# Staging buffers for storing the new node rows at the end of round 0, and the place of the extras store in round 1's lane-fetch stream

A Trainium2 kernel in raw Bass, reviewed for correctness before it was run.

## The reference

~~~python
import numpy as np
import jax
import jax.numpy as jnp
def _softmax(x, axis=-1):
    return jax.nn.softmax(x, axis=axis)
def _gelu(x):
    return jax.nn.gelu(x, approximate=True)
def _silu(x):
    return jax.nn.silu(x)
def _sigmoid(x):
    return jax.nn.sigmoid(x)
def _layernorm(x, axis=-1, eps=1e-05):
    m = jnp.mean(x, axis=axis, keepdims=True)
    v = jnp.var(x, axis=axis, keepdims=True)
    return (x - m) / jnp.sqrt(v + eps)
def _scatter_add(tgt, idx, src, axis=0):
    return tgt.at[idx].add(src)
def _segment_sum(src, seg, n):
    return jax.ops.segment_sum(src, seg, n)
kernel_name = 'mk_gnn_preln_d1_gnn_r8_5211be'
def setup_inputs(seed: int=0):
    np.random.seed(seed)
    _w = jnp.asarray
    def _rec_inputs():
        import jax
        import jax.numpy as jnp
        _gk = jax.random.key(seed)
        x = -0.000202 + 1 * jax.random.normal(jax.random.fold_in(_gk, 1), (12500, 64), jnp.float32)
        src = jax.random.randint(jax.random.fold_in(_gk, 2), (400000,), 0, 12500, jnp.int32)
        dst = jax.random.randint(jax.random.fold_in(_gk, 3), (400000,), 0, 12500, jnp.int32)
        _o = jnp.argsort(dst, stable=True)
        src = src[_o]
        dst = dst[_o]
        edge_weight1 = 9.9816e-05 + 0.999782 * jax.random.normal(jax.random.fold_in(_gk, 12), (400000, 1), jnp.float32)
        return (x, src, dst, edge_weight1)
    x, src, dst, edge_weight1 = _rec_inputs()
    def _L0_gnn_setup():
        import jax, jax.numpy as jnp
        import numpy as np
        N = 12500
        E = 156250
        H = 64
        T = 2
        def _gru_cell(inp, h, Wih, bih, Whh, bhh):
            gi = inp @ Wih.T + bih
            gh = h @ Whh.T + bhh
            i_r, i_z, i_n = jnp.split(gi, 3, axis=1)
            h_r, h_z, h_n = jnp.split(gh, 3, axis=1)
            r = jax.nn.sigmoid(i_r + h_r)
            z = jax.nn.sigmoid(i_z + h_z)
            n = jnp.tanh(i_n + r * h_n)
            return (1.0 - z) * n + z * h
        key = jax.random.key(seed)
        ks = jax.random.split(key, 10)
        s = 0.1
        return {'x': jax.random.normal(ks[0], (N, H), dtype=jnp.float32), 'edge_index': jax.random.randint(ks[1], (2, E), 0, N, dtype=jnp.int64), 'edge_attr': jax.random.normal(ks[2], (E, 1), dtype=jnp.float32), 'msg_W': jax.random.normal(ks[3], (T, H, 2 * H + 1), dtype=jnp.float32) * s, 'msg_b': jax.random.normal(ks[4], (T, H), dtype=jnp.float32) * s, 'gru_Wih': jax.random.normal(ks[5], (T, 3 * H, H), dtype=jnp.float32) * s, 'gru_bih': jax.random.normal(ks[6], (T, 3 * H), dtype=jnp.float32) * s, 'gru_Whh': jax.random.normal(ks[7], (T, 3 * H, H), dtype=jnp.float32) * s, 'gru_bhh': jax.random.normal(ks[8], (T, 3 * H), dtype=jnp.float32) * s}
    _L0_gnn_all = _L0_gnn_setup()
    _L0_gnn_in = {k: v for k, v in _L0_gnn_all.items() if k in ('msg_W', 'msg_b', 'gru_Wih', 'gru_bih', 'gru_Whh', 'gru_bhh')}
    del _L0_gnn_all
    return {'x': x, 'src': src, 'dst': dst, 'edge_weight1': edge_weight1, 'L0_gnn_msg_W': _L0_gnn_in['msg_W'], 'L0_gnn_msg_b': _L0_gnn_in['msg_b'], 'L0_gnn_gru_Wih': _L0_gnn_in['gru_Wih'], 'L0_gnn_gru_bih': _L0_gnn_in['gru_bih'], 'L0_gnn_gru_Whh': _L0_gnn_in['gru_Whh'], 'L0_gnn_gru_bhh': _L0_gnn_in['gru_bhh']}
def reference(x, src, dst, edge_weight1, L0_gnn_msg_W, L0_gnn_msg_b, L0_gnn_gru_Wih, L0_gnn_gru_bih, L0_gnn_gru_Whh, L0_gnn_gru_bhh):
    import jax
    import jax.numpy as jnp
    def _L0_gnn_ref(x, edge_index, edge_attr, msg_W, msg_b, gru_Wih, gru_bih, gru_Whh, gru_bhh):
        import jax, jax.numpy as jnp
        import numpy as np
        N = 12500
        E = 156250
        H = 64
        T = 2
        def _gru_cell(inp, h, Wih, bih, Whh, bhh):
            gi = inp @ Wih.T + bih
            gh = h @ Whh.T + bhh
            i_r, i_z, i_n = jnp.split(gi, 3, axis=1)
            h_r, h_z, h_n = jnp.split(gh, 3, axis=1)
            r = jax.nn.sigmoid(i_r + h_r)
            z = jax.nn.sigmoid(i_z + h_z)
            n = jnp.tanh(i_n + r * h_n)
            return (1.0 - z) * n + z * h
        row, col = (edge_index[0], edge_index[1])
        num_rounds = msg_W.shape[0]
        for t in range(num_rounds):
            src = x[row]
            dest = x[col]
            m_input = jnp.concatenate([dest, src, edge_attr], axis=1)
            messages = m_input @ msg_W[t].T + msg_b[t]
            agg = jax.ops.segment_sum(messages, row, num_segments=x.shape[0])
            x = _gru_cell(agg, x, gru_Wih[t], gru_bih[t], gru_Whh[t], gru_bhh[t])
        return x
    edge_index = jnp.stack([src, dst])
    h = jnp.maximum(_layernorm(x, axis=-1), 0.0)
    x = x + _L0_gnn_ref(h, edge_index, edge_weight1, L0_gnn_msg_W, L0_gnn_msg_b, L0_gnn_gru_Wih, L0_gnn_gru_bih, L0_gnn_gru_Whh, L0_gnn_gru_bhh)
    return x
_drawn_inputs = setup_inputs
def setup_inputs(seed=0):
    import zlib
    import numpy as np
    out = dict(_drawn_inputs(seed))
    spreads = {}
    factors = {}
    for name, (base, spread) in spreads.items():
        noise = np.random.default_rng([zlib.crc32(name.encode()), seed]).standard_normal(out[name].shape)
        drawn = base * np.exp(spread * noise) if base else spread * noise
        out[name] = jnp.asarray(drawn.astype(out[name].dtype))
    for name, factor in factors.items():
        out[name] = (out[name] * factor).astype(out[name].dtype)
    return out
~~~

## The kernel before

This version passed the check below.

Parts that the change does not touch are left out, as marked.

~~~python
import itertools
from contextlib import ExitStack
import concourse.bass as bass
from concourse import mybir
P = 128
F32 = mybir.dt.float32
F16 = mybir.dt.float16
BF16 = mybir.dt.bfloat16
I32 = mybir.dt.int32
I16 = mybir.dt.int16
U8 = mybir.dt.uint8
ALU = mybir.AluOpType
ACT = mybir.ActivationFunctionType
AX = mybir.AxisListType
EPS = 1e-5
SLOTS = 64
F16_TOP = 60000.0
LO = 2048.0
ATTR_TOP = 16.0
NOWHERE = 1.75 * 2.0 ** 127
UJ = 4
NQ = 4
TENSOR_PATH, GENERAL_PATH = 0, 1
PEELED = 4
LAG = 3
HALVES = (slice(0, 64), slice(64, 128))
# ... lines 27 to 33 left out
def wait(engine, sem, value):
    if not isinstance(value, int) or value > 0:
        engine.wait_ge(sem, value)
def past(i, n):
    return not isinstance(i, int) or i >= n
def in_pairs(engine, n, body, peeled=PEELED):
# ... lines 40 to 79 left out
def build(nc, x, src, dst, attr, msg_W, msg_b, Wih, bih, Whh, bhh, out):
    N, H = x.shape
    E = src.shape[0]
    ROUNDS = msg_W.shape[0]
    NT = -(-N // P)
    NP = NT * P
    TAIL = N - (NT - 1) * P
    ET = E // P
    C = 112
    EW = -(-E // C)
    LAST = E - (C - 1) * EW
    HELD = P - 32
    SORTED = -(-EW // 64) * 64
    FRONT = SLOTS + 1
    NB = NT // 2
    J = -(-C // 2)
    NU = -(-J // UJ)
    JP = NU * UJ
    UQ = -(-NU // NQ)
    QC = UQ * UJ * 2
    assert ROUNDS > 1 and P >= C >= NT and C > HELD and 0 < LAST <= EW and (P - C) * EW <= E and E % P == 0 and J == JP and NU % 2 == 0 and N * P < 1 << 22 and H == 64 and NT % 2 == 0 and NU > (NQ - 1) * UQ and UQ >= LAG and N >= P
    HA = H + 2
    G = 3 * H
    SKIP = float(1 << 22)
    TOP, OFF = 13, 32
    MID = 2 * (NT // 4 + 1)
    TH = MID * P
# ... lines 107 to 109 left out
    SUM_AT, TURN_AT, GATES_AT, SIGMOID_AT, TANH_AT = 3, 1, 5, 8, 3
    DEEP = 10
    def units_of(q):
        return range(q * UQ, min(q * UQ + UQ, NU))
    with ExitStack() as ctx:
# ... lines 115 to 118 left out
        def sb(name, shape, dt=F32, scope=ctx):
            return scope.enter_context(nc.sbuf_tensor(fresh(name), shape, dt))
        def ps(name, shape, dt=F32, scope=ctx):
            return scope.enter_context(nc.psum_tensor(fresh(name), shape, dt))
        def sem(name):
            return ctx.enter_context(nc.semaphore(name))
# ... lines 125 to 129 left out
        def dram(name, shape, dt=F32):
            return nc.dram_tensor(name, shape, dt, kind="Internal").ap()
# ... lines 132 to 148 left out
        begun = sem("begun")
        def plain(ins):
            return ins.wait_op(begun, 1, "sem-ge")
        zeros = sb("zeros", [P, HA])
# ... lines 153 to 189 left out
        N_CONST, N_INPUTS, N_BIASES = 9, 16 * (2 + 2 * ROUNDS), 16 * 3 * ROUNDS
# ... lines 191 to 217 left out
        EARLY = 2 * (NB // 14)
# ... lines 219 to 230 left out
        with nc.Block() as block:
# ... lines 232 to 291 left out
            def _(act):
# ... lines 293 to 309 left out
                for r in range(ROUNDS):
                    act.wait_ge(turned, r + 1)
                    nc.scalar.activation(wihT[:, r, :], ps_a[0:H, 0:G], ACT.Copy).then_inc(gate_w, 1)
                    nc.scalar.activation(w_node[0:H, r, 0:2 * H], ps_b[0:H, 0:2 * H], ACT.Copy).then_inc(gate_w, 1)
                    nc.scalar.activation(w_node[0:H, r, 3 * H:4 * H], ps_b[0:H, 2 * H:G], ACT.Copy).then_inc(gate_w, 1)
                for m in range(EARLY // 2, EARLY):
                    count_below(m)
# ... lines 317 to 370 left out
        STAGES = merge_stages(SORTED)
        LAST_STAGES = last_stages(SORTED)
        FIRST_STEPS = sum(len(stage) for stage in STAGES)
        LAST_STEP = FIRST_STEPS + sum(len(stage) for stage in LAST_STAGES[:-1])
# ... lines 375 to 471 left out
        WIDE = [n for ops, _ in stages() for n, width, _ in ops if width >= 1024]
        PER_JOB = 13
        SUMS = 4
        MEAN = SUMS - (-NT // PER_JOB)
        SQUARES = MEAN + 2
        VAR = SQUARES - (-NT // PER_JOB)
        ROOT = VAR + 2
        NORMS = ROOT + 3
        HIGH = NORMS - (-NT // 8)
        LOW = HIGH + 4
        BUSY = [*range(SUMS, MEAN), *range(SQUARES, VAR), HIGH, HIGH + 1, LOW, LOW + 1]
        COUNTING = [job for job in range(MEAN, len(WIDE)) if job not in BUSY][:NB - EARLY]
# ... lines 484 to 486 left out
        with nc.Block() as block:
# ... lines 488 to 533 left out
            def _(act):
# ... lines 535 to 553 left out
                def row_sums(tiles):
                    act.wait_ge(rows_in, 32)
                    for t in tiles:
                        nc.scalar.activation(spread_out[:, t, :], h[:, t, 0:H], ACT.Copy, accum_out=total[:, t:t + 1]).then_inc(sums_done, 1)
                def square_sums(tiles):
                    act.wait_ge(sums_done, NT)
# ... lines 560 to 563 left out
                def normed(tiles):
                    act.wait_ge(norms_ready, 3)
                    for t in tiles:
                        nc.scalar.activation(h[:, t, 0:H], h[:, t, 0:H], ACT.Relu, bias=shift[:, t:t + 1],
                                             scale=rstd[:, t:t + 1]).then_inc(sums_done, 1)
                def job_of(job):
                    half = slice(0, NT // 2) if job in (HIGH, LOW) else slice(NT // 2, NT)
# ... lines 571 to 576 left out
                    elif job in (HIGH, HIGH + 1):
                        act.wait_ge(sums_done, 3 * NT + 1)
                        nc.scalar.activation(parts[:, half, 0:H], h[:, half, 0:H], ACT.Copy).then_inc(sums_done, 1)
                    elif job in (LOW, LOW + 1):
                        act.wait_ge(norms_ready, 4)
                        nc.scalar.activation(parts[:, half, H:2 * H], rest[:, half, :], ACT.Copy, scale=LO).then_inc(low_ready, 1)
                    if job == ROOT:
                        act.wait_ge(norms_ready, 2)
# ... lines 585 to 593 left out
                for ops, moves in stages():
# ... lines 595 to 601 left out
                    for v in range(2):
                        wait(act, passed[v], 2 * steps_done)
                        wait(act, carried[v], moves_done[v])
                        for source, target in moves[v]:
                            nc.scalar.activation(target, source, ACT.Copy).then_inc(carried[v], 1)
                        moves_done[v] += len(moves[v])
                    steps_done += len(ops)
# ... lines 609 to 678 left out
        ENDS = [0, *(4 * (NT * part // (4 * 49)) for part in (16, 30, 40)), NT]
        GROUPS = [range(ENDS[a], ENDS[a + 1]) for a in range(4)]
        ROOM = max(len(g) for g in GROUPS)
# ... lines 682 to 689 left out
        lanes16 = pairs.rearrange("p n v -> p (n v)")[:, 0:NT * SLOTS // 2].bitcast(F16).rearrange("p (s k) -> p s k", s=NT)
        attr_high = room[:, 3 * ROOM * SLOTS:3 * ROOM * SLOTS + ROOM * JP // 2].bitcast(F16).rearrange("p (s j) -> p s j", s=ROOM)
        start_i = sb("start_i", [P, NB], I32, scope=spread_scope)
        own_start = sb("own_start", [P, 1], scope=spread_scope)
        edge, inside = [planes[:].rearrange("p v n -> p (v n)")[:, 2 * SORTED + k * NT:2 * SORTED + (k + 1) * NT].rearrange("p (e m) -> p e m", e=2)
                        for k in range(2)]
        assert 2 * (LAST // SLOTS - 1) > NT and 2 * NT <= 1024
        check = sb("check", [P, 6], scope=spread_scope)
        over = sb("over", [6, 4], scope=spread_scope)
        attr_two = attr_room[:].bitcast(F16)[:, 0:2 * NT * JP].rearrange("p (s j v) -> p s j v", s=NT, v=2)
        ps_src = [ps(f"ps_src{b}", [P, 512], scope=spread_scope) for b in range(2)]
        ps_attr = [ps(f"ps_attr{b}", [P, 512], scope=spread_scope) for b in range(2)]
        ps_check = ps("ps_check", [P, 512], scope=spread_scope)
        PACKS = [range(4 * k, min(4 * k + 4, NT)) for k in range(-(-NT // 4))]
# ... lines 704 to 720 left out
        with nc.Block() as block:
# ... lines 722 to 769 left out
            def _(act):
                for g, group in enumerate(GROUPS):
                    act.wait_ge(dst_ready, g + 1)
                    nc.scalar.activation(lanes16[0:C, group[0]:group[-1] + 1, :], dst_part[0:C, 0:len(group), :],
                                         ACT.Copy).then_inc(lanes_ready, 1)
                    packs = [(k, pack) for k, pack in enumerate(PACKS) if pack[0] in group]
                    for k, pack in packs:
                        act.wait_ge(src_ps, k + 1)
                        for half in range(2):
                            nc.scalar.activation(src_lane[half * SLOTS:(half + 1) * SLOTS, pack[0]:pack[-1] + 1, :],
                                                 ps_src[k % 2][0:SLOTS, 0:len(pack) * C]
                                                 .rearrange("p (s j h) -> p s j h", j=J, h=2)[:, :, :, half],
                                                 ACT.Copy).then_inc(src_kept, 1)
                    for k, pack in packs:
                        act.wait_ge(attr_ps, k + 1)
                        for half in range(2):
                            nc.scalar.activation(attr_slot[half * SLOTS:(half + 1) * SLOTS, pack[0]:pack[-1] + 1, :],
                                                 ps_attr[k % 2][0:SLOTS, 0:len(pack) * C]
                                                 .rearrange("p (s j h) -> p s j h", j=J, h=2)[:, :, :, half],
                                                 ACT.Copy).then_inc(attr_kept, 1)
            @block.vector
            def _(dve):
# ... lines 792 to 835 left out
                def split_attr(g):
# ... lines 837 to 839 left out
                    step(nc.vector.tensor_tensor(attr_slot[:, at, :], attr_slot[:, at, :], attr_high[:, 0:n, :], ALU.subtract))
                    step(nc.vector.tensor_scalar(attr_two[:, at, :, 1], attr_slot[:, at, :], LO, None, ALU.mult))
                    step(nc.vector.tensor_copy(attr_two[:, at, :, 0], attr_high[:, 0:n, :]))
                decode(0)
# ... lines 844 to 855 left out
        windows_scope = ctx.enter_context(ExitStack())
        rows_next = sb("rows_next", [P, C, 2 * H], F16, scope=windows_scope)
        rows_of = (rows_now, rows_next)
        def only(bind, path):
# ... lines 860 to 864 left out
                        program(engine)
            return bound
        def sums_round(r, scope):
            copied, scaled, turned_now = [[sb(f"{name}{b}", [P, n], scope=scope) for b in range(2)] for name, n in
                                          (("copied", H), ("scaled", H), ("turned_now", 2 * P))]
            if r == 0:
                extras = [sb(f"extras{b}", [P, H], scope=scope) for b in range(2)]
            else:
                extras_across = sb("extras_across", [P, 2 * P], scope=scope)
            rz, tn, cand = [sb(name, [P, 2, n], scope=scope) for name, n in (("rz", 2 * H), ("tn", H), ("cand", H))]
            src1 = [sb(f"src1{q}", [P, UQ * UJ // 2, P, 2], F16, scope=scope) for q in range(NQ)]
            more = r + 1 < ROUNDS
            flipped = r > 0
            ring = NU if r == 0 else 4
            width = 2 * H + 4 if r == 0 else 2 * H
            rows = sb("rows", [P, ring, UJ, width], F16, scope=scope)
            x_rows = attr_room[:, 0:NT * H].rearrange("p (t f) -> p t f", t=NT)
            if more:
                new_parts = sb("new_parts", [P, 2, 2 * H], F16, scope=scope)
                new_rest = sb("new_rest", [P, 2, H], scope=scope)
            else:
                out_rows = sb("out_rows", [P, 2, H], scope=scope)
            ps_rows = [ps(f"ps_rows{b}", [P, 512], scope=scope) for b in range(4)]
            if flipped:
                sums = [sb(f"sums{b}", [H, P], scope=scope) for b in range(2)]
            else:
                sums = [sb(f"sums{b}", [P, width], scope=scope) for b in range(2)]
                joined = [sb(f"joined{b}", [P, H], scope=scope) for b in range(2)]
            ps_sum = [ps(f"ps_sum{b}", [P, 512], scope=scope) for b in range(2)]
            ps_T = ps("ps_T2", [P, 512], scope=scope)
            ps_gates = ps("ps_gates", [P, 512], scope=scope)
            names = ("rows_zero", "dst1_ready", "src1_ready", "gathered", "rows_ready", "scattered", "sum_ready", "attr_sum",
                     "extras_zero", "extras_ready", "scaled_ready", "copied_ready", "turned", "T_ready", "gates_ready",
                     "rz_ready", "tn_ready", "cand_ready", "mixed", "h_new", "ones_ready", "joined_ready")
            (rows_zero, dst1_ready, src1_ready, gathered, rows_ready, scattered, sum_ready, attr_sum,
             extras_zero, extras_ready, scaled_ready, copied_ready, turned, T_ready, gates_ready,
             rz_ready, tn_ready, cand_ready, mixed, h_new, ones_ready, joined_ready) = [path_sem(f"{n}_{r}") if not flipped or n not in ("attr_sum", "ones_ready", "rows_zero", "extras_zero", "extras_ready") else None for n in names]
            lanes_in = lanes_in_of[r]
            extras_turned, extras_kept, extras_out, ones_in = [path_sem(f"{n}_{r}") if flipped else None
                                                               for n in ("extras_turned", "extras_kept", "extras_out", "ones_in")]
            extras_in = [path_sem(f"extras_in{r}_{b}") for b in range(2)] if flipped else None
            new_high = path_sem(f"new_high{r}") if more else None
            new_left = path_sem(f"new_left{r}") if more else None
            new_low = path_sem(f"new_low{r}") if more else None
            new_stored = path_sem(f"new_stored{r}") if more else None
            next_in = path_sem(f"next_in{r}") if more else None
            attr_put = path_sem(f"attr_put{r}") if r == 0 else None
            x_in = None if more else path_sem(f"x_in{r}")
            out_ready = None if more else path_sem(f"out_ready{r}")
            out_stored = None if more else path_sem(f"out_stored{r}")
            def fetch_lanes(engine, s):
                for q in range(NQ):
                    engine.wait_ge(dst1_ready, (s - 1) * NQ + q + 1)
                    fetch_some_lanes(engine, s, r, q)
                    if r == 0:
                        put_attr(engine, s - 1, q)
            def put_attr(engine, s, q):
                units = units_of(q)
                wait(engine, scattered, done_with(s, q))
                plain(nc.gpsimd.tensor_copy(
                    rows[:, units[0]:units[-1] + 1, :, 2 * H:2 * H + 2].rearrange("p u k v -> p (u k) v"),
                    attr_two[:, bass.ds(s, 1), units[0] * UJ:(units[-1] + 1) * UJ, :]
                    .rearrange("p o j v -> p (o j) v"))).then_inc(attr_put, 1)
            def done_with(s, q):
                return (s - 1) * NU + units_of(q)[-1] + 1
            with nc.Block() as block:
                @only(block.sync, TENSOR_PATH)
                def _(sp):
                    def fetch_extras(k, b):
                        wait(sp, gates_ready, k - 1)
                        plain(sp.dma_start(turned_now[b][H + 1:H + 3, P:2 * P],
                                           extras_dram[bass.ds(k, 1), :, :].rearrange("o v p -> (o v) p"))).then_inc(extras_in[b], 16)
                    if not more:
                        def body(s, b, half):
                            if past(s, 1):
                                fetch_lanes(sp, s)
                            if not past(s, 1):
                                sp.wait_ge(extras_kept, 1)
                                sp.dma_start(extras_dram.rearrange("t v p -> t (v p)"), extras_across[0:NT, :]).then_inc(extras_out, 16)
                                sp.wait_ge(extras_out, 16)
                                sp.wait_ge(ones_in, 4)
                            else:
                                fetch_extras(s - 1, 1 - b)
                        in_pairs(sp, NT, body, DEEP)
                        fetch_extras(NT - 1, (NT - 1) % 2)
                        for b in range(2):
                            sp.wait_ge(extras_in[b], 16 * (NT // 2))
                        return
                    with sp.Fori(0, C) as c:
                        at = sp.value_load(first[0:1, bass.ds(c, 1)], min_val=0, max_val=NP - P)
                        span = sp.value_load(spans[0:1, bass.ds(c, 1)], min_val=1, max_val=NT // 2)
                        sp.wait_ge(new_stored, 16 * span)
                        sp.dma_start(rows_of[(r + 1) % 2][:, bass.ds(c, 1), :].rearrange("p o f -> p (o f)"),
                                     parts_dram[(r + 1) % 2][bass.ds(at, P), :]).then_inc(next_in, 16)
                    sp.wait_ge(next_in, 16 * C)
                @only(block.gpsimd, TENSOR_PATH)
                def _(pool):
                    def two(t, p):
                        return t[:, bass.ds(2 * p, 2), 0:H]
                    def copy_now(k, b):
                        wait(pool, turned, k - 1)
                        plain(nc.gpsimd.tensor_copy(copied[b][:], h[:, bass.ds(k, 1), 0:H].rearrange("p o f -> p (o f)"))).then_inc(copied_ready, 1)
                    def fetch_x(p):
                        wait(pool, x_in, 16 * p)
                        if not isinstance(p, int) or p < NT // 2 - 1:
                            plain(pool.dma_start(x_rows[:, bass.ds(2 * p, 2), :],
                                                 x[bass.ds(2 * p * P, 2 * P), :].rearrange("(t q) f -> q t f", t=2))).then_inc(x_in, 16)
                            return
                        for i, n in enumerate((P, TAIL)):
                            plain(pool.dma_start(x_rows[0:n, 2 * p + i, :], x[(2 * p + i) * P:(2 * p + i) * P + n, :])).then_inc(x_in, 16)
                    def put_out(p):
                        pool.wait_ge(h_new, p + 1)
                        wait(pool, out_stored, 16 * p)
                        plain(nc.gpsimd.tensor_tensor(out_rows[:], two(x_rows, p), two(h, p), ALU.add)).then_inc(out_ready, 1)
                        pool.wait_ge(out_ready, p + 1)
                        if not isinstance(p, int) or p < NT // 2 - 1:
                            plain(pool.dma_start(out[bass.ds(2 * p * P, 2 * P), :].rearrange("(t q) f -> q t f", t=2),
                                                 out_rows[:])).then_inc(out_stored, 16)
                            return
                        for i, n in enumerate((P, TAIL)):
                            plain(pool.dma_start(out[(2 * p + i) * P:(2 * p + i) * P + n, :], out_rows[0:n, i, :])).then_inc(out_stored, 16)
                    if not more:
                        def body(s, b, half):
                            copy_now(s, b)
                            if b == 0 and past(s, 6):
                                put_out(half - 3)
                            if b == 1 and past(s, 3):
                                fetch_x(half - 1)
                        in_pairs(pool, NT, body, DEEP)
                        fetch_x(NT // 2 - 1)
                        pool.wait_ge(x_in, 16 * (NT // 2 + 1))
                        for p in range(NT // 2 - 3, NT // 2):
                            put_out(p)
                        pool.wait_ge(out_stored, 16 * (NT // 2 + 1))
                        return
                    def store_rows(p):
                        pool.wait_ge(new_low, p + 1)
                        plain(pool.dma_start(parts_dram[(r + 1) % 2][bass.ds(2 * p * P, 2 * P), :].rearrange("(t q) f -> q t f", t=2),
                                             new_parts[:])).then_inc(new_stored, 16)
                    def body(s, b, half):
                        if past(s, 1):
                            fetch_lanes(pool, s)
                        if past(s, 2):
                            copy_now(s - 2, b)
                        if b == 1 and past(s, 7):
                            store_rows(half - 3)
                    in_pairs(pool, NT, body, DEEP)
                    for q in range(NQ):
                        if r == 0:
                            put_attr(pool, NT - 1, q)
                    for k in range(NT - 2, NT):
                        copy_now(k, k % 2)
                    for p in range(NT // 2 - 3, NT // 2):
                        store_rows(p)
                @only(block.tensor, TENSOR_PATH)
                def _(te):
                    def gather(s, u, b):
# ... lines 1022 to 1053 left out
                    def turn(k, b):
# ... lines 1055 to 1058 left out
                        if flipped:
                            te.wait_ge(extras_kept, 1)
                            nc.tensor.matmul(ps_T[high, 0:P], copied[b][:], ident[:], start=True, stop=True)
                            nc.tensor.matmul(ps_T[low, 0:P], scaled[b][:], ident[:], start=True, stop=True).then_inc(turned, 1)
# ... lines 1063 to 1090 left out
                    def body(s, b, half):
                        later_tile = past(s, 1)
                        for u in range(NU):
                            gather(s, u, b)
                            if flipped and not later_tile and u == TURN_AT:
                                turn_extras()
                            if u >= LAG:
                                scatter(s, u - LAG, b)
                            elif later_tile:
                                scatter(s - 1, NU - LAG + u, 1 - b)
                            if past(s, 2) and u == TURN_AT:
                                turn(s - 2, b)
                            if past(s, 2) and u == GATES_AT:
                                gates(s - 2, b, half - 1)
                    in_pairs(te, NT, body, DEEP)
                    for u in range(NU - LAG, NU):
                        if flipped and u < NU - LAG + 2:
                            turn(NT - 2 + u - NU + LAG, u - NU + LAG)
                        scatter(NT - 1, u, (NT - 1) % 2)
                    for k in range(NT - 2, NT):
                        if not flipped:
                            turn(k, k % 2)
                        gates(k, k % 2, k // 2)
                @only(block.scalar, TENSOR_PATH)
                def _(act):
                    def take(s, u, b):
# ... lines 1117 to 1120 left out
                        nc.scalar.activation(rows[:, (u + NU * b) % ring, 0:n, 0:2 * H], cut(ps_rows[(u + NU * b) % 4][:])[:, 0:n, :],
                                             ACT.Copy).then_inc(rows_ready, 1)
                    def take_sum(k, b):
                        act.wait_ge(scattered, (k + 1) * NU)
                        wait(act, joined_ready, k - 1)
                        if flipped:
                            nc.scalar.activation(sums[b][:], ps_sum[b][P - H:P, 0:P], ACT.Copy, scale=1.0 / LO).then_inc(sum_ready, 1)
                            return
                        if r == 0:
                            wait(act, attr_sum, 2 * (k - 1))
                        nc.scalar.activation(sums[b][:], ps_sum[b][:, 0:width], ACT.Copy).then_inc(sum_ready, 1)
                    def take_turned(k, b):
                        act.wait_ge(turned, k + 1)
                        wait(act, gates_ready, k - 1)
                        n = P if flipped else 2 * P
                        nc.scalar.activation(turned_now[b][:, 0:n], ps_T[:, 0:n], ACT.Copy).then_inc(T_ready, 1)
                    def take_extras():
                        act.wait_ge(extras_turned, 1)
                        nc.scalar.activation(extras_across[0:NT, :], ps_T[0:NT, 0:2 * P], ACT.Copy).then_inc(extras_kept, 1)
                    gates_of = ps_gates[:].rearrange("p (i c) -> p i c", i=2)
                    def sigmoids(p):
                        act.wait_ge(gates_ready, 2 * p + 2)
                        wait(act, h_new, p)
                        nc.scalar.activation(rz[:], gates_of[:, :, 0:2 * H], ACT.Sigmoid).then_inc(rz_ready, 1)
                    def take_high(p):
                        act.wait_ge(h_new, p + 1)
                        wait(act, new_stored, 16 * p)
                        plain(nc.scalar.activation(new_parts[:, :, 0:H], h[:, bass.ds(2 * p, 2), 0:H], ACT.Copy)).then_inc(new_high, 1)
                    def take_low(p):
                        act.wait_ge(new_left, p + 1)
                        nc.scalar.activation(new_parts[:, :, H:2 * H], new_rest[:], ACT.Copy, scale=LO).then_inc(new_low, 1)
                    def tanhs(p):
                        act.wait_ge(tn_ready, p + 1)
                        wait(act, h_new, p)
                        nc.scalar.activation(cand[:], tn[:], ACT.Tanh).then_inc(cand_ready, 1)
                    if r == 0:
                        act.wait_ge(rows_zero, 1)
                    def body(s, b, half):
                        one_back = past(s, 1)
                        for u in range(NU):
                            take(s, u, b)
                            if flipped and not one_back and u == TURN_AT + 1:
                                take_extras()
                            if one_back and u == SUM_AT:
                                take_sum(s - 1, 1 - b)
                            if past(s, 2) and u == TURN_AT + 1:
                                take_turned(s - 2, b)
                            if b == 1 and past(s, 3) and u == SIGMOID_AT:
                                sigmoids(half - 1)
                            if b == 0 and past(s, 4) and u == TANH_AT:
                                tanhs(half - 2)
                            if more and b == 1 and past(s, 5) and u == SIGMOID_AT - 1:
                                take_high(half - 2)
                            if more and b == 0 and past(s, 6) and u == TANH_AT + 1:
                                take_low(half - 3)
                    in_pairs(act, NT, body, DEEP)
                    b = (NT - 1) % 2
                    last = NT // 2 - 1
                    if more:
                        take_low(last - 2)
                    if not flipped:
                        take_sum(NT - 1, b)
                    take_turned(NT - 2, 1 - b)
# ... lines 1184 to 1199 left out
                def _(dve):
# ... lines 1201 to 1216 left out
                    def node_sums(k, b):
                        both = edge_sums[:, bass.ds(k, 1), :].rearrange("p o f -> p (o f)")
                        if flipped:
                            wait(dve, turned, k - 1)
                            plain(nc.vector.tensor_scalar(scaled[b][:], h[:, bass.ds(k, 1), 0:H].rearrange("p o f -> p (o f)"),
                                                          both[:, 1:2], None, ALU.mult)).then_inc(scaled_ready, 1)
                            dve.wait_ge(sum_ready, k + 1)
# ... lines 1224 to 1228 left out
                        wait(dve, turned, k - 1)
                        nc.vector.scalar_tensor_tensor(out=joined[b][:], in0=sums[b][:, H:2 * H], scalar=1.0 / LO,
                                                       in1=sums[b][:, 0:H], op0=ALU.mult, op1=ALU.add).then_inc(joined_ready, 1)
                        if r == 0:
                            nc.vector.scalar_tensor_tensor(out=both[:, 0:1], in0=sums[b][:, P + 1:P + 2], scalar=1.0 / LO,
                                                           in1=sums[b][:, P:P + 1], op0=ALU.mult,
                                                           op1=ALU.add).then_inc(attr_sum, 1)
                            plain(nc.vector.tensor_copy(both[:, 1:2], sums[b][:, P + 2:P + 3])).then_inc(attr_sum, 1)
                            dve.wait_ge(attr_sum, 2 * k + 2)
                        plain(nc.vector.tensor_scalar(scaled[b][:], h[:, bass.ds(k, 1), 0:H].rearrange("p o f -> p (o f)"),
                                                      both[:, 1:2], None, ALU.mult)).then_inc(scaled_ready, 1)
                        plain(nc.vector.tensor_copy(extras[b][:, 0:2], both)).then_inc(extras_ready, 1)
                    gates_of = ps_gates[:].rearrange("p (i c) -> p i c", i=2)
                    def tanh_inputs(p):
                        dve.wait_ge(rz_ready, p + 1)
                        wait(dve, cand_ready, p)
                        nc.vector.tensor_tensor(tn[:], rz[:, :, 0:H], gates_of[:, :, G:4 * H], ALU.mult).then_inc(mixed, 1)
                        dve.wait_ge(mixed, 3 * p + 1)
                        nc.vector.tensor_tensor(tn[:], tn[:], gates_of[:, :, 2 * H:G], ALU.add).then_inc(tn_ready, 1)
                    def mix(p):
                        dve.wait_ge(cand_ready, p + 1)
                        now = h[:, bass.ds(2 * p, 2), 0:H]
                        plain(nc.vector.tensor_tensor(tn[:], now, cand[:], ALU.subtract)).then_inc(mixed, 1)
                        dve.wait_ge(mixed, 3 * p + 2)
                        nc.vector.tensor_tensor(tn[:], tn[:], rz[:, :, H:2 * H], ALU.mult).then_inc(mixed, 1)
                        dve.wait_ge(mixed, 3 * p + 3)
                        plain(nc.vector.tensor_tensor(now, tn[:], cand[:], ALU.add)).then_inc(h_new, 1)
                    def left_over(p):
                        dve.wait_ge(new_high, p + 1)
                        wait(dve, new_low, p)
                        plain(nc.vector.tensor_tensor(new_rest[:], h[:, bass.ds(2 * p, 2), 0:H], new_parts[:, :, 0:H],
                                                      ALU.subtract)).then_inc(new_left, 1)
                    if flipped:
                        for b in range(2):
                            nc.vector.memset(turned_now[b][H:P, P:2 * P], 0.0).then_inc(ones_in, 1)
                        dve.wait_ge(ones_in, 2)
                        for b in range(2):
                            nc.vector.memset(turned_now[b][H:H + 1, P:2 * P], 1.0).then_inc(ones_in, 1)
                        dve.wait_ge(ones_in, 4)
                    else:
                        for b in range(2):
                            nc.vector.memset(extras[b][:], 0.0).then_inc(extras_zero, 1)
                        dve.wait_ge(extras_zero, 2)
                        for b in range(2):
                            nc.vector.memset(extras[b][:, 2:3], 1.0).then_inc(extras_zero, 1)
                        dve.wait_ge(extras_zero, 4)
                    if r == 0:
                        nc.vector.memset(rows[:, :, :, 2 * H + 2:width], 0.0).then_inc(rows_zero, 1)
                        dve.wait_ge(rows_zero, 1)
                        nc.vector.memset(rows[:, :, :, 2 * H + 2:2 * H + 3], 1.0).then_inc(ones_ready, 1)
                        dve.wait_ge(ones_ready, 1)
                    def body(s, b, half):
                        one_hots(s, 0)
                        if past(s, 2):
                            node_sums(s - 2, b)
                        one_hots(s, 1)
                        if b == 0 and past(s, 4):
                            tanh_inputs(half - 2)
                        if b == 1 and past(s, 5):
                            mix(half - 2)
                        one_hots(s, 2)
                        if more and b == 0 and past(s, 6):
                            left_over(half - 3)
                        one_hots(s, 3)
# ... lines 1293 to 1307 left out
        def general_round(r, scope):
# ... lines 1309 to 1342 left out
            N_OWN = 6
# ... lines 1344 to 1428 left out
            with nc.Block() as block:
# ... lines 1430 to 1453 left out
                def _(act):
                    def body(k, b, half):
                        act.wait_ge(T_turned, k + 1)
                        wait(act, gates_ready, 2 * half)
                        nc.scalar.activation(sumT[b][0:H, :], ps_T[0:H, 0:P], ACT.Copy).then_inc(T_ready, 1)
                        nc.scalar.activation(hT[b][:], ps_T[0:HA, P:2 * P], ACT.Copy).then_inc(T_ready, 1)
                        act.wait_ge(gi_ready, k + 1)
                        nc.scalar.activation(rz[b][:], gi[b][:, 0:2 * H], ACT.Sigmoid).then_inc(rz_ready, 1)
# ... lines 1462 to 1521 left out
_INS = ["x", "src", "dst", "edge_weight1", "L0_gnn_msg_W", "L0_gnn_msg_b", "L0_gnn_gru_Wih", "L0_gnn_gru_bih",
        "L0_gnn_gru_Whh", "L0_gnn_gru_bhh"]
def kernel(**inputs):
# ... lines 1525 to 1530 left out
    for name in _INS:
        a = _np.ascontiguousarray(inputs[name])
        arrays[f"in_{name}_dram"] = a
        args.append(nc.dram_tensor(f"in_{name}_dram", a.shape, _mybir.dt.from_np(a.dtype), kind="ExternalInput").ap())
    out = nc.dram_tensor("out_0_dram", inputs["x"].shape, F32, kind="ExternalOutput").ap()
# ... lines 1536 to 1539 left out
~~~

## The change

The last pair of tiles in round 0 gets its own staging tile, `last_parts`. ScalarE can then split that pair into high and low halves without first waiting for the previous pair's store to leave `new_parts`, which shortens the tail before round 1's windows can be loaded. In round 1 the sync engine's store of the turned extras moves behind the lane fetch for tile 1, so the first lane fetch no longer queues behind a DRAM round trip that is only needed by the first gates.

~~~diff
--- before.py
+++ after.py
@@ -879,9 +879,9 @@
             width = 2 * H + 4 if r == 0 else 2 * H
             rows = sb("rows", [P, ring, UJ, width], F16, scope=scope)
             x_rows = attr_room[:, 0:NT * H].rearrange("p (t f) -> p t f", t=NT)
             if more:
-                new_parts = sb("new_parts", [P, 2, 2 * H], F16, scope=scope)
+                new_parts, last_parts = [sb(name, [P, 2, 2 * H], F16, scope=scope) for name in ("new_parts", "last_parts")]
                 new_rest = sb("new_rest", [P, 2, H], scope=scope)
             else:
                 out_rows = sb("out_rows", [P, 2, H], scope=scope)
             ps_rows = [ps(f"ps_rows{b}", [P, 512], scope=scope) for b in range(4)]
@@ -911,8 +911,10 @@
             attr_put = path_sem(f"attr_put{r}") if r == 0 else None
             x_in = None if more else path_sem(f"x_in{r}")
             out_ready = None if more else path_sem(f"out_ready{r}")
             out_stored = None if more else path_sem(f"out_stored{r}")
+            def parts_of(p):
+                return last_parts if isinstance(p, int) and p == NT // 2 - 1 else new_parts
             def fetch_lanes(engine, s):
                 for q in range(NQ):
                     engine.wait_ge(dst1_ready, (s - 1) * NQ + q + 1)
                     fetch_some_lanes(engine, s, r, q)
@@ -937,14 +939,13 @@
                     if not more:
                         def body(s, b, half):
                             if past(s, 1):
                                 fetch_lanes(sp, s)
-                            if not past(s, 1):
-                                sp.wait_ge(extras_kept, 1)
-                                sp.dma_start(extras_dram.rearrange("t v p -> t (v p)"), extras_across[0:NT, :]).then_inc(extras_out, 16)
-                                sp.wait_ge(extras_out, 16)
-                                sp.wait_ge(ones_in, 4)
-                            else:
+                                if not past(s, 2):
+                                    sp.wait_ge(extras_kept, 1)
+                                    sp.dma_start(extras_dram.rearrange("t v p -> t (v p)"), extras_across[0:NT, :]).then_inc(extras_out, 16)
+                                    sp.wait_ge(extras_out, 16)
+                                    sp.wait_ge(ones_in, 4)
                                 fetch_extras(s - 1, 1 - b)
                         in_pairs(sp, NT, body, DEEP)
                         fetch_extras(NT - 1, (NT - 1) % 2)
                         for b in range(2):
@@ -999,9 +1000,9 @@
                         return
                     def store_rows(p):
                         pool.wait_ge(new_low, p + 1)
                         plain(pool.dma_start(parts_dram[(r + 1) % 2][bass.ds(2 * p * P, 2 * P), :].rearrange("(t q) f -> q t f", t=2),
-                                             new_parts[:])).then_inc(new_stored, 16)
+                                             parts_of(p)[:])).then_inc(new_stored, 16)
                     def body(s, b, half):
                         if past(s, 1):
                             fetch_lanes(pool, s)
                         if past(s, 2):
@@ -1143,13 +1144,14 @@
                         wait(act, h_new, p)
                         nc.scalar.activation(rz[:], gates_of[:, :, 0:2 * H], ACT.Sigmoid).then_inc(rz_ready, 1)
                     def take_high(p):
                         act.wait_ge(h_new, p + 1)
-                        wait(act, new_stored, 16 * p)
-                        plain(nc.scalar.activation(new_parts[:, :, 0:H], h[:, bass.ds(2 * p, 2), 0:H], ACT.Copy)).then_inc(new_high, 1)
+                        if parts_of(p) is new_parts:
+                            wait(act, new_stored, 16 * p)
+                        plain(nc.scalar.activation(parts_of(p)[:, :, 0:H], h[:, bass.ds(2 * p, 2), 0:H], ACT.Copy)).then_inc(new_high, 1)
                     def take_low(p):
                         act.wait_ge(new_left, p + 1)
-                        nc.scalar.activation(new_parts[:, :, H:2 * H], new_rest[:], ACT.Copy, scale=LO).then_inc(new_low, 1)
+                        nc.scalar.activation(parts_of(p)[:, :, H:2 * H], new_rest[:], ACT.Copy, scale=LO).then_inc(new_low, 1)
                     def tanhs(p):
                         act.wait_ge(tn_ready, p + 1)
                         wait(act, h_new, p)
                         nc.scalar.activation(cand[:], tn[:], ACT.Tanh).then_inc(cand_ready, 1)
@@ -1255,9 +1257,9 @@
                         plain(nc.vector.tensor_tensor(now, tn[:], cand[:], ALU.add)).then_inc(h_new, 1)
                     def left_over(p):
                         dve.wait_ge(new_high, p + 1)
                         wait(dve, new_low, p)
-                        plain(nc.vector.tensor_tensor(new_rest[:], h[:, bass.ds(2 * p, 2), 0:H], new_parts[:, :, 0:H],
+                        plain(nc.vector.tensor_tensor(new_rest[:], h[:, bass.ds(2 * p, 2), 0:H], parts_of(p)[:, :, 0:H],
                                                       ALU.subtract)).then_inc(new_left, 1)
                     if flipped:
                         for b in range(2):
                             nc.vector.memset(turned_now[b][H:P, P:2 * P], 0.0).then_inc(ones_in, 1)
~~~

## The check

The check is the build for the chip, then a run in the instruction-level simulator with its race detector on. The run must end, and the outputs must be finite and agree with the reference within bounds. The ways it can end:

A. it passes
B. a data race: two accesses to the same memory (SBUF, PSUM or DRAM) that nothing orders, a PSUM bank conflict among them
C. a semaphore race: a wait that different increments can meet, or an increment or clear that is not ordered with a wait and can change what the wait sees
D. deadlock or hang: instructions wait on each other for ever, whether the build finds the cycle, the simulator stops, or the run times out
E. NaN or inf turns up in an output or on the way
F. wrong values: finite, but they differ from the reference by more than the check allows
G. a read of memory that was never written or still holds another tile's data, or an access out of bounds
H. the build refuses the kernel: no space, an operand or instruction that the hardware rules do not allow, or a check of the builder such as low-precision accumulation
I. the chip stops the program with an error

## The review, before the run

Sizes: N = 12500 gives NT = 98, so there are 49 pairs, p = 0..48. C = 112, EW = 3572, NU = 14.

**Choice of buffer: safe.** `parts_of(p)` returns `last_parts` only for the Python int 48. The loop bodies call `take_high(half - 2)`, `take_low(half - 3)`, `left_over(half - 3)` and `store_rows(half - 3)`, which reach at most 46. Pair 48 is therefore handled in the epilogues. The visible ones use ints; the DVE one and part of the ScalarE one are hidden.

**`last_parts`: safe as data.**
- `take_high(48)` writes the high half after `h_new >= 49`.
- `left_over(48)` reads it after `new_high >= 49`.
- `take_low(48)` writes the low half after `new_left >= 49`.
- `store_rows(48)` reads both after `new_low >= 49`.
- `new_rest` is still guarded by `wait(dve, new_low, p)`.
- Nothing writes `last_parts` a second time.

**`new_stored`: the weak point.** Before the change, `wait(act, new_stored, 16 * p)` in `take_high(p)` did two jobs. It protected `new_parts`, and it kept store p from being issued until store p-1 had fully completed. Increments of `new_stored` were thus a single chain. SP relied on that with `sp.wait_ge(new_stored, 16 * span)`, which takes the count 16·span to mean that pairs 0..span-1 are in DRAM.

For p = 48 that wait is gone. The last remaining one, in `take_high(47)`, asks for 16·47 = 752, which covers stores 0..46. Store 47 is issued after `new_low >= 48` and store 48 after `new_low >= 49`. The visible chain to store 48 (`h_new`, `new_high`, `new_left`, `new_low`) never waits for store 47. Both can be in flight on one semaphore, each worth 16.

A wait for 768 (span 48) can then be met by store 47, by store 48, or by parts of each. The Trainium skill's DMA page warns of this case: two in-flight DMAs sharing one semaphore can satisfy an intermediate count early, and sharing a queue does not order their completion.

**Does span 48 occur?** Chunk c starts near sorted dst 3572·c/32.
- c = 107: about 11944; its 128-row window ends near 12071, in pair 47, so span is 48.
- c = 108: about 12055, ending near 12182, again pair 47.
- c = 110 and 111 reach pair 48, so span is 49 and the total of 784 is unambiguous.

Drawn data moves these starts by only a few nodes. The span formula is hidden, but a slightly more conservative one would still give 48 for some chunk. If the wait passes early, SP's DMA reads rows of `parts_dram` that store 47 has not landed. The semaphore ambiguity comes before that DRAM race.

Elsewhere the file avoids this pattern. `extras_in` has one semaphore per parity, and `x_in` and `out_stored` are waited to their issued total before the next pair's DMA. Only a detector that trusts Pool queue order would accept the new version.

**Round 1 extras store: safe.**
- At s = 1, an int because ten trips are peeled, SP runs `fetch_lanes(sp, 1)`, the extras store, the `extras_out` and `ones_in` waits, then `fetch_extras(0, 0)`.
- The lane fetch needs `dst1_ready` 1..4, from tile 0's one-hots.
- `extras_kept` comes from ScalarE at s = 0, after TensorE's `turn_extras`. Neither depends on the moved store, so there is no cycle.
- The first user of the extras is `gates(0)` at s = 2.
- `ones_in >= 4` still precedes every extras DMA into `turned_now` rows H+1..H+2.
- Fetch counts stay 49 per parity, matching `16 * (NT // 2)`.

**Space.** `last_parts` adds 2·128·2 = 512 bytes per partition in round 0. Total use is not fully visible, so a small risk remains.

**Numerics.** Shapes, dtypes and arithmetic are unchanged.

Least trust: `sp.wait_ge(new_stored, 16 * span)` at span 48, now that stores 47 and 48 are unordered.

A 17%, B 11%, C 62%, D 2%, E 1%, F 2%, G 1%, H 3%, I 1%.

Forecast: C.

## The result

The version failed with a semaphore race.

~~~text
SemaphoreRace: SP (I-14542) waits for semaphore $194 new_stored0 >= 768, which can be met by Pool (I-3241) (incremented it to 768) and also by Pool (I-3243) (incremented it to 784): on hardware the wait may pass after either.
~~~

## The repair

A later version passed the same check. Against the failing version:

~~~diff
--- before.py
+++ after.py
@@ -994,18 +994,20 @@
                         in_pairs(pool, NT, body, DEEP)
                         fetch_x(NT // 2 - 1)
                         pool.wait_ge(x_in, 16 * (NT // 2 + 1))
                         for p in range(NT // 2 - 3, NT // 2):
                             put_out(p)
                         pool.wait_ge(out_stored, 16 * (NT // 2 + 1))
                         return
                     def store_rows(p):
                         pool.wait_ge(new_low, p + 1)
+                        if parts_of(p) is last_parts:
+                            pool.wait_ge(new_stored, 16 * p)
                         plain(pool.dma_start(parts_dram[(r + 1) % 2][bass.ds(2 * p * P, 2 * P), :].rearrange("(t q) f -> q t f", t=2),
                                              parts_of(p)[:])).then_inc(new_stored, 16)
                     def body(s, b, half):
                         if past(s, 1):
                             fetch_lanes(pool, s)
                         if past(s, 2):
                             copy_now(s - 2, b)
                         if b == 1 and past(s, 7):
                             store_rows(half - 3)
~~~

## Why

**The lines.** The fault is in `take_high`, where the change put the old wait under a condition:

`if parts_of(p) is new_parts:`
`    wait(act, new_stored, 16 * p)`

Before the change, `wait(act, new_stored, 16 * p)` stood before the write for every pair (for p = 0 there is no earlier store, and `wait` emits nothing). It kept `new_parts` from being overwritten while a store was still reading it. It also meant that store p could not be issued until stores 0..p-1 had fully counted on `new_stored`.

That second effect ran through the chain of waits. `take_high(p)` raises `new_high`, `left_over(p)` waits for that and raises `new_left`, `take_low(p)` raises `new_low`, and `store_rows(p)` begins with `pool.wait_ge(new_low, p + 1)`. The separate buffer made the first purpose unnecessary for the last pair. The second was dropped with it.

**The arithmetic.**
- N = 12500 and P = 128 give NT = 98, so there are 49 pairs, p = 0..48. Each store adds 16, and the total is 784.
- `take_high(47)` still waits for 16·47 = 752, so store 47 is issued after stores 0..46 have landed.
- `parts_of(48)` is `last_parts`, so `take_high(48)` waits for `h_new` (and `begun`, through `plain`) but not for `new_stored`. In the printed code nothing then holds store 48 back until store 47 has landed. Store 48 follows store 47 on Pool only in issue order.
- SP waits with `sp.wait_ge(new_stored, 16 * span)`. A window with span 48 waits for 768; by the review's reading of `spans`, that is one whose last row lies in pair 47.

With both stores in flight from a count of 752, 32 increments are outstanding. Any 16 of them bring the count to 768.

The tool reports exactly this wait, `new_stored0 >= 768`. Its two candidates took the count to 768 and to 784, the last two steps of the 49. These values fit stores 47 and 48 landing in issue order in the simulator.

**The repair.** It adds two lines in `store_rows`:

`if parts_of(p) is last_parts:`
`    pool.wait_ge(new_stored, 16 * p)`

For p = 48, Pool waits for 768 before it issues the last store. At that point only stores 0..47 exist, and they sum to exactly 768, so Pool's own wait is unambiguous. SP's wait for 768 can now be met only by store 47, and its wait for 784 needs both.

This is a cure, because the last two DMAs are no longer in flight together on one semaphore. It also keeps part of the change: ScalarE and VectorE may still split the last pair into `last_parts` while store 47 runs. Only the issue of store 48 waits.

**What has nothing to do with it.** The repair leaves these as the failing version had them: the buffer itself, the choice of tile through `parts_of(p)` in `take_high`, `take_low`, `left_over` and `store_rows`, and the moved extras store in round 1. A later version with all of them passed.

**Not settled.** The formula behind `spans` is in lines left out, so which window waited for 768 is an estimate. The run stopped at the semaphore report. It does not show whether a read of `parts_dram` would also have been reported as a data race, or whether any values came out wrong.

## On a chip

It could do harm on a chip. The Trainium skill's DMA page says that a DMA's 16 increments come from engines that finish independently, and that two DMAs in flight on one semaphore were observed to let a wait pass before the earlier one had fully landed. By the code, SP could then load `parts_dram` rows that store 47 had not yet written and give round 1 wrong rows, which nothing in the printed code would notice; how often the timing would allow it is not shown.

## The review in hindsight

The review was right, in cause and in letter. The deciding step was to ask what else the removed wait had been doing: "it kept store p from being issued until store p-1 had fully completed." It then put numbers on the gap (752 as the last guarded count, 768 and 784 after it) and looked for a reader that waits at an intermediate count.

It also asked whether such a reader exists, and estimated that windows 107 and 108 end in pair 47 and so have span 48. The tool's 768 confirms that some window does; it does not say which.

One small gap: the window list skips c = 109, which starts near 12167 and ends at about 12294, close to the start of pair 48 at row 12288. It may fall on either side, and the forecast did not depend on it.

## What to carry to other kernels

When a change adds a buffer and drops the wait that guarded its reuse, list everything that wait ordered, including the issue of the next DMA on the same semaphore. A wait for an intermediate count of a DMA semaphore does not show that the earlier DMAs have landed if a later DMA on that semaphore can be in flight before the count is reached. Work it out for the last trips with real numbers: the last count still guarded, the total in flight after it, and every reader that waits in between. If the overlap is wanted for compute only, put the wait just before the DMA is issued, as the repair does.
